# A change to a kernel

A Trainium2 kernel in raw Bass. Each change is traced through the code before it is run; then its result is given, and at the end why.

## The inputs

The reference program's inputs, by name, type and shape:

~~~text
x: float32 [8, 256, 128]
ctx_1024: float32 [8, 64, 128]
mask_1x1xSxS2_fk1: float32 [1, 1, 256, 64]
mask_BxSxS2_bk1: bool [8, 256, 64]
L0_xattn_wq: float32 [128, 128]
L0_xattn_bq: float32 [128]
L0_xattn_wk: float32 [128, 128]
L0_xattn_bk: float32 [128]
L0_xattn_wv: float32 [128, 128]
L0_xattn_bv: float32 [128]
L0_xattn_wo: float32 [128, 128]
L0_xattn_bo: float32 [128]
L0_ffn_n1_w: float32 [128]
L0_ffn_n2_w: float32 [128]
L0_ffn_wq: float32 [128, 128]
L0_ffn_wk: float32 [128, 128]
L0_ffn_wv: float32 [128, 128]
L0_ffn_wo: float32 [128, 128]
L0_ffn_qn_w: float32 [8]
L0_ffn_kn_w: float32 [8]
L0_ffn_gate_w: float32 [4, 128]
L0_ffn_e0_up: float32 [256, 128]
L0_ffn_e0_down: float32 [128, 256]
L0_ffn_e1_w1: float32 [256, 128]
L0_ffn_e1_w2: float32 [256, 128]
L0_ffn_e1_down: float32 [128, 256]
L0_ffn_e2_l1: float32 [256, 128]
L0_ffn_e2_l2: float32 [256, 256]
L0_ffn_e2_l3: float32 [256, 256]
L0_ffn_e2_l4: float32 [128, 256]
L0_ffn_e3_down: float32 [128, 128]
L0_ffn_e3_up: float32 [256, 128]
L0_ffn_e3_out: float32 [128, 256]
L1_xattn_wq: float32 [16, 128, 64]
L1_xattn_bq: float32 [16, 64]
L1_xattn_wk: float32 [16, 128, 64]
L1_xattn_bk: float32 [16, 64]
L1_xattn_wv: float32 [16, 128, 64]
L1_xattn_bv: float32 [16, 64]
L1_xattn_wo: float32 [1024, 128]
L1_xattn_bo: float32 [128]
L1_ffn_gate_w: float32 [128, 8]
L1_ffn_w1: float32 [8, 128, 512]
L1_ffn_w3: float32 [8, 128, 512]
L1_ffn_w2: float32 [8, 512, 128]
L2_xattn_Wq: float32 [128, 128]
L2_xattn_bq: float32 [128]
L2_xattn_Wk: float32 [128, 128]
L2_xattn_bk: float32 [128]
L2_xattn_Wv: float32 [128, 128]
L2_xattn_bv: float32 [128]
L2_xattn_Wo: float32 [128, 128]
L2_xattn_bo: float32 [128]
L2_ffn_Wg: float32 [8, 128]
L2_ffn_W1: float32 [8, 256, 128]
L2_ffn_W2: float32 [8, 256, 128]
L2_ffn_W3: float32 [8, 128, 256]
L3_xattn_w_cq: float32 [128]
L3_xattn_b_cq: float32 []
L3_xattn_w_c: float32 [128]
L3_xattn_b_c: float32 []
L3_xattn_w_q: float32 [128]
L3_xattn_b_q: float32 []
L3_xattn_W_l: float32 [128, 512]
L3_xattn_b_l: float32 [128]
L3_ffn_gate_w: float32 [64, 128]
L3_ffn_gate_bias: float32 [64]
L3_ffn_eg_w: float32 [64, 64, 128]
L3_ffn_eu_w: float32 [64, 64, 128]
L3_ffn_ed_w: float32 [64, 128, 64]
L3_ffn_sg_w: float32 [128, 128]
L3_ffn_su_w: float32 [128, 128]
L3_ffn_sd_w: float32 [128, 128]
~~~

## The kernel

This version passes the check below. Parts that the changes do not touch are left out, as marked.

~~~python
from contextlib import ExitStack
import concourse.bass as bass
from concourse import mybir
F32 = mybir.dt.float32
F32R = mybir.dt.float32r
BF16 = mybir.dt.bfloat16
U8 = mybir.dt.uint8
ALU = mybir.AluOpType
ACT = mybir.ActivationFunctionType
X = mybir.AxisListType.X
P = 128
B, S, D = 8, 256, 128
KEYS = 64
TILES = B * S // P
TPB = S // P
HEADS = 16
HD = D // HEADS
GROUP = 4
GROUPS = TILES // GROUP
BIG = 1.0e30
EPS_LN, EPS_RMS = 1.0e-5, 1.1920929e-07
KEEP = 32
def wait(eng, sem, value):
    if not isinstance(value, int) or value > 0:
        eng.wait_ge(sem, value)
def ds(i, n):
    return bass.ds(i * n, n)
# ... lines 28 to 30 left out
    def sb(self, name, shape, dt=F32):
        return self.stack.enter_context(self.nc.sbuf_tensor(self.tag + name, shape, dt))
    def ps(self, name, cols=512):
        return self.stack.enter_context(self.nc.psum_tensor(self.tag + name, [P, cols], F32))
    def sem(self, name):
        handle = self.stack.enter_context(self.nc.semaphore(self.tag + name))
        if self.tag:
            SPENT.append(handle.num)
        return handle
# ... lines 40 to 52 left out
def normalise(nc, tag, src, ident, root, out_T, center=True, second=None, out_natural=None, channel_scale=1.0,
# ... lines 54 to 56 left out
    with ExitStack() as stack:
# ... lines 58 to 65 left out
        ps_t = [m.ps(f"ps_t{i}") for i in range(2)]
        E = gate_w.shape[1] if gate_w is not None else 0
# ... lines 68 to 198 left out
HG = 4
ROWS = 3 * HG * HD
SUBSETS = HEADS // HG
PAIR = TPB * P
NA = 8 * HD + 8
def keep_busy(nc, bank, ones, times):
    for _ in range(times):
# ... lines 206 to 226 left out
        for row, part in ((0, 0), (32, 0 if out is self.q else 1), (64, 1 if out is self.q else 0)):
# ... lines 228 to 234 left out
def open_small(nc, tag, x, ident, root, zT, w, st, ctx2T, groupmask, takes, loads=None, arrived=None, ident_loaded=None,
               first=None):
# ... lines 237 to 244 left out
        ps_t = [m.ps(f"ps_t{i}") for i in range(2)]
# ... lines 246 to 254 left out
        cols = lambda g: slice(g * 512, (g + 1) * 512)
# ... lines 256 to 447 left out
def attend_small(nc, tag, x, w, st, ident, ident_r, groupmask, scale, ones_b, mask=None, loads=None):
    RING = 3
# ... lines 450 to 452 left out
        mx = [m.sb(f"mx{i}", [P, TPB, HEADS]) for i in range(2)]
        pT = [m.sb(f"pT{i}", [P, 8, PAIR]) for i in range(2)]
        rden = [m.sb(f"rden{i}", [P, 2, 8]) for i in range(2)]
        on = [m.sb(f"on{i}", [P, D]) for i in range(2)]
        onT = [m.sb(f"onT{i}", [P, P]) for i in range(2)]
        ps_s = [m.ps(f"ps_s{i}") for i in range(2)]
        ps_t = [m.ps(f"ps_t{i}") for i in range(RING)]
        ps_o = m.ps("ps_o")
# ... lines 461 to 467 left out
        cols = lambda b: slice(b * PAIR, (b + 1) * PAIR)
# ... lines 469 to 536 left out
            def project(n):
                pe.wait_ge(onT_ready, n + 1)
                nc.tensor.matmul(ps_w[:, 0:P], onT[n % 2][:, :], w["wo"][:, :], start=True, stop=True)\
                    .then_inc(w_done, 1)
# ... lines 541 to 643 left out
            def add(n):
                dve.wait_ge(w_done, n + 1)
                dve.wait_ge(bias_added, n + 1)
                nc.vector.tensor_tensor(x[:, n, :], x[:, n, :], ps_w[:, 0:P], ALU.add).then_inc(x_done, 1)
# ... lines 648 to 686 left out
def attend_wide(nc, tag, x, w, zT, kT_all, vT_all, ident, neg, ident_b, loads=None):
    scale = 0.125
    with ExitStack() as stack:
# ... lines 690 to 695 left out
        mx = [m.sb(f"mx{i}", [P, HEADS]) for i in range(2)]
        den = [m.sb(f"den{i}", [P, HEADS]) for i in range(2)]
        pT = [m.sb(f"pT{i}", [P, 8, P]) for i in range(2)]
        ps_q = m.ps("ps_q", 1024)
        ps_s = m.ps("ps_s", 1024)
        ps_t = m.ps("ps_t", 1024)
        ps_v = m.ps("ps_v", 512)
        ps_o = m.ps("ps_o", 512)
# ... lines 704 to 809 left out
        def _(dve):
            def step(t, r, b):
# ... lines 812 to 833 left out
                if live(t, 4):
                    dve.wait_ge(o_done, t - 3)
                    dve.wait_ge(bias_added, t - 3)
                    row = x[:, bass.ds(t - 4, 1), :].rearrange("p a b -> p (a b)")
                    nc.vector.tensor_tensor(row, row, ps_o[:, 0:D], ALU.add).then_inc(x_done, 1)
            rotate(dve, step)
def project_self(nc, tag, w, zT, ident, q_all, k_all, v_all, eps_tile):
    HALF = TILES // 2
    with ExitStack() as stack:
# ... lines 843 to 848 left out
        ps_t = {n: [m.ps(f"ps_{n}{i}") for i in range(2)] for n in "qk"}
# ... lines 850 to 854 left out
        flat = lambda half: ms[:, half.start:half.stop, :].rearrange("p a b -> p (a b)")
# ... lines 856 to 858 left out
        def _(pe):
            def project(t):
                if t >= 2:
                    pe.wait_ge(ms_ready, t - 1)
                nc.tensor.matmul(ps_p[t % 2][:, 0:3 * D], zT[:, t * P:(t + 1) * P], w["wqkv"][:, :],
                                 start=True, stop=True).then_inc(p_done, 1)
# ... lines 865 to 882 left out
        def _(act):
# ... lines 884 to 893 left out
            def high(t):
# ... lines 895 to 923 left out
        def _(dve):
# ... lines 925 to 932 left out
            def low(t):
                dve.wait_ge(high_ready, t + 1)
                for n in "qk":
                    r = low_rows[n]
                    part = out_of[n][r, t, :, :].rearrange("p g c -> p (g c)")
# ... lines 938 to 949 left out
def attend_self(nc, tag, x2, w, q_all, k_all, v_all, ident, groupmask, causal, ident_b):
    scale = float(HD) ** -0.5
    NA = 8 * HD + 8
    CH = 12
    with ExitStack() as stack:
        m = Memory(nc, stack, tag)
        qs = [m.sb(f"qs{i}", [ROWS, HEADS // HG, P], F32R) for i in range(2)]
        keys = m.sb("keys", [ROWS, TPB, HEADS // HG, P])
# ... lines 958 to 960 left out
        mx = [m.sb(f"mx{i}", [P, 4]) for i in range(2)]
        pT = [m.sb(f"pT{i}", [P, 4, P]) for i in range(2)]
        rden = m.sb("rden", [P, 2, 8])
        on = m.sb("on", [P, D])
        onT = m.sb("onT", [P, P])
        ps_s = [m.ps(f"ps_s{i}") for i in range(2)]
        ps_t = [m.ps(f"ps_t{i}") for i in range(2)]
        ps_o = [m.ps(f"ps_o{i}") for i in range(2)]
# ... lines 969 to 1019 left out
        def _(pool):
            def fill(b):
# ... lines 1022 to 1030 left out
                for kb in range(2):
                    out = vaug[kb][:, :, :].rearrange("p a (h c) -> p (a h) c", c=NA + HD)[:, :, 0:HD]
                    src = v_all[:, bass.ds(b * 2 + kb, 1), :].rearrange("p a (h d) -> p (a h) d", d=HD)
# ... lines 1034 to 1039 left out
        def _(pe):
            def step(n, r, b):
                if alive(n, 0):
# ... lines 1043 to 1050 left out
                    if r < 4:
                        keys = kbd[:, 4 * r:4 * r + 4, 0:P]
                        out3 = out[:, :].rearrange("p (h k) -> p h k", k=P)
                        diag, heads = out3, 4
                    else:
                        keys = kbd[:, 2 * (r - 4):2 * (r - 4) + 2, :]
# ... lines 1057 to 1094 left out
        def _(act):
            def step(n, r, b):
                if alive(n, 2):
                    act.wait_ge(t_done, n - 1)
                    wait(act, pv_done, n - 3)
                    nc.scalar.activation(pT[r % 2][:, :, :].rearrange("p a b -> p (a b)"), ps_t[r % 2][:, :],
                                         ACT.Copy).then_inc(pT_ready, 1)
                if alive(n, 0):
                    act.wait_ge(sub_done, n + 1)
                    nc.scalar.activation(sm[r % 3][:, :], sm[r % 3][:, :], ACT.Exp, scale=scale).then_inc(p_ready, 1)
                if found := finishing(TURN, r, b):
# ... lines 1106 to 1108 left out
                    nc.scalar.activation(onT[:, :], ps_w[:, 0:P], ACT.Copy).then_inc(onT_ready, 1)
            rotate_chunks(act, step, 8)
        @block.vector
        def _(dve):
# ... lines 1113 to 1115 left out
            for kb in range(2):
                ones = vaug[kb][:, :, 0:8 * (NA + 1)].rearrange("p a (h c) -> p a h c", c=NA + 1)
# ... lines 1118 to 1123 left out
            def step(n, r, b):
                if alive(n, 0):
                    heads = 4 if r < 4 else 2
                    dve.wait_ge(s_done, n + 1)
# ... lines 1128 to 1131 left out
                    nc.vector.tensor_tensor(sm[r % 3][:, :].rearrange("p (h k) -> p h k", h=heads), s3,
                                            mx[r % 2][:, 0:heads].unsqueeze(2).broadcast_to([P, heads, 512 // heads]),
                                            ALU.subtract).then_inc(sub_done, 1)
                if found := finishing(NORMALISE, r, b):
# ... lines 1136 to 1140 left out
                    dve.drain()
                    nc.vector.tensor_tensor(on[:, :].rearrange("p (a h d) -> p a h d", a=2, d=HD),
                                            halves[:, :, 0:8 * HD].rearrange("p a (h d) -> p a h d", d=HD),
                                            rden[:, :, :].unsqueeze(3).broadcast_to([P, 2, 8, HD]), ALU.mult)\
                        .then_inc(on_ready, 1)
                if found := finishing(ADD, r, b):
                    par, tile = found
                    dve.wait_ge(w_done, tile + 1)
# ... lines 1149 to 1309 stand in the diff
    rest, key = m.sb("g_rest", sh), m.sb("g_key", sh)
    mx, s1, s2 = m.sb("g_mx", [P, TILES]), m.sb("g_s1", [P, TILES]), m.sb("g_s2", [P, TILES])
    wide = lambda t: t[:, :].unsqueeze(2).broadcast_to(sh)
    ranks = rank[:, 0:E].unsqueeze(1).broadcast_to(sh)
    def first_of_max(values, out):
        nc.vector.tensor_reduce(mx[:, :], values, X, ALU.max)
        dve.drain()
        nc.vector.tensor_tensor(key[:, :, :], values, wide(mx), ALU.is_equal)
# ... lines 1318 to 1325 left out
    nc.vector.tensor_tensor(e[:, :, :], L[:, :, :], wide(mx), ALU.subtract).then_inc(dve_sem, 1)
# ... lines 1327 to 1346 left out
    last = nc.vector.tensor_tensor(G[:, :, :], sel[:, :, :], wide(s2), ALU.mult)
# ... lines 1348 to 1350 left out
class StreamedExperts:
    NAMES = ("w1", "w3", "w2")
    def __init__(self, nc, m, zero, E, NF, w1, w3, w2):
        self.nc, self.zero, self.E, self.NF, self.src = nc, zero, E, NF, (w1, w3, w2)
        slots = lambda n, dt: [m.sb(f"{n}_{i}", [P, NF * P], dt) for i in range(2)]
        self.raw = {n: slots(n, F32) for n in self.NAMES}
        self.high = {n: slots(n + "h", F32R) for n in self.NAMES}
        self.low = {n: slots(n + "l", F32R) for n in self.NAMES}
        self.loaded = [m.sem(f"w_loaded{i}") for i in range(2)]
        self.low_made = m.sem("low_made")
    def load(self, sp, p, e):
        for name, src in zip(self.NAMES, self.src):
            sp.dma_start(self.raw[name][e][:, :], src[bass.ds(p * 2 + e, 1)].rearrange("a p n -> p (a n)"))\
                .then_inc(self.loaded[e], 16)
    def split_step(self, pool, e, i):
        name = self.NAMES[i % 3]
        raw, high, low = (w[name][e][:, :] for w in (self.raw, self.high, self.low))
# ... lines 1368 to 1372 left out
        last = self.nc.gpsimd.tensor_tensor(low, raw, high, ALU.subtract)
# ... lines 1374 to 1387 left out
def experts_gated(nc, tag, x, z, L, rank, weights, ident, gates_dram, room, then_load=None):
    E, NF = weights.E, weights.NF
    U = 2 * GROUPS * NF
    K = 2 * GROUPS
    RING = 4
# ... lines 1393 to 1402 left out
    with ExitStack() as stack:
# ... lines 1404 to 1413 left out
        ps_a = [m.ps(f"ps_a{i}") for i in range(2)]
        ps_b = [m.ps(f"ps_b{i}") for i in range(2)]
        ps_y = [m.ps(f"ps_y{i}") for i in range(2)]
        ps_t = [m.ps(f"ps_t{i}") for i in range(2)]
# ... lines 1418 to 1431 left out
        def _(sp):
            def fetch_gate(p, k):
                src = gates_dram[bass.ds(p * 2 + k // GROUPS, 1), k % GROUPS * 512:(k % GROUPS + 1) * 512]
# ... lines 1435 to 1456 left out
            def add(p, k):
                pool.wait_ge(scale_done, p * K + k + 1)
                cols = slice(k % GROUPS * 512, (k % GROUPS + 1) * 512)
                nc.gpsimd.tensor_tensor(room[:, cols], room[:, cols], scaled[k % 2][:, :], ALU.add).then_inc(summed, 1)
# ... lines 1461 to 1533 left out
        def _(act):
# ... lines 1535 to 1544 left out
            def high(p, u):
# ... lines 1546 to 1598 left out
BATCH = 3
# ... lines 1600 to 1603 left out
class SortedWeights:
    RAW = 4
    def __init__(self, nc, m, NF, w1, w3, w2):
        self.nc, self.NF, self.src = nc, NF, (w1, w3, w2)
        self.F = NF * P
        self.span = 2 * self.F
        self.raw = [m.sb(f"raw{i}", [P, 3 * self.F]) for i in range(self.RAW)]
        self.high, self.low, self.down = (m.sb(n, [P, SORT_E * self.span], F32R) for n in ("high", "low", "down"))
        self.loaded = [m.sem(f"loaded{i}") for i in range(self.RAW)]
        self.high_made, self.low_made = m.sem("high_made"), m.sem("low_made")
    def load(self, sp, e):
        for i, src in enumerate(self.src):
# ... lines 1616 to 1624 left out
    def views(self, e):
        raw = self.raw[e % self.RAW]
        cols = slice(e * self.span, (e + 1) * self.span)
# ... lines 1628 to 1630 left out
    def make_high(self, act, e):
        up, down, high, _, down_high, _ = self.views(e)
        act.wait_ge(self.loaded[e % self.RAW], 48 * (e // self.RAW + 1))
        self.nc.scalar.activation(high, up, ACT.Copy)
        self.nc.scalar.activation(down_high, down, ACT.Copy).then_inc(self.high_made, 1)
    def make_low(self, dve, e):
        up, down, high, low, down_high, down_low = self.views(e)
        dve.wait_ge(self.high_made, e + 1)
        self.nc.vector.tensor_tensor(low, up, high, ALU.subtract)
        self.nc.vector.tensor_tensor(down_low, down, down_high, ALU.subtract).then_inc(self.low_made, 1)
def experts_sorted(nc, tag, x, L, rank, sort, weights, ident, rows, drams, prefilled, signals, then_load=None):
    NF, F = weights.NF, weights.F
    E = SORT_E
    CELLS = TILES * E
# ... lines 1645 to 1647 left out
    with ExitStack() as stack:
        m = Memory(nc, stack, tag)
        sh = [P, TILES, E]
        first, second, rest, key, place = (m.sb(n, sh) for n in ("first", "second", "rest", "key", "place"))
        chosen = m.sb("chosen", sh, BF16)
        mx1, mx2, top, share1, share2 = (m.sb(n, [P, TILES]) for n in ("mx1", "mx2", "top", "share1", "share2"))
# ... lines 1654 to 1667 left out
        part = [m.sb(f"part{i}", [P, D]) for i in range(2)]
# ... lines 1669 to 1683 left out
        ps_r, ps_c = ps_z[:, 0:CELLS], ps_y[:, 0:CELLS]
# ... lines 1685 to 1696 left out
        def _(sp):
# ... lines 1698 to 1707 left out
            for g in range(GROUPS):
                for k in range(PICKS):
                    first_row = k * B * S + g * GROUP * P
                    src = y_dram[first_row:first_row + GROUP * P, :].rearrange("(t p) d -> p t d", p=P)
# ... lines 1712 to 1743 left out
        def _(pe):
            pe.wait_ge(chosen_ready, 1)
            cells = chosen[:, :, :].rearrange("p t e -> p (t e)")
            nc.tensor.matmul(ps_c, sort["ones"], cells, start=True, stop=True)
            nc.tensor.matmul(ps_r, sort["upper"], cells, start=True, stop=False, skip_group_check=True)
            for t in range(1, TILES):
                last = nc.tensor.matmul(ps_r[:, t * E:], sort["ones"], cells[:, 0:CELLS - t * E], start=False,
                                        stop=t == TILES - 1, skip_group_check=True)
# ... lines 1752 to 1779 left out
            def down(j, off):
# ... lines 1781 to 1783 left out
                for f in range(NF):
                    hh, hl = (t[j % 2][:, f * P:(f + 1) * P] for t in (h_high, h_low))
                    both, one = (weights.down[:, bass.ds(off + f * 2 * D, n)] for n in (2 * D, D))
# ... lines 1787 to 1841 left out
        def _(dve):
            wide = lambda t: t[:, :].unsqueeze(2).broadcast_to(sh)
# ... lines 1844 to 1937 left out
def experts_mixed(nc, tag, x, x2, w, zT, L, rank):
    HID = ("a0", "a1", "u0", "u1", "b0", "b1", "g0", "v0", "g1", "v1", "c0", "c1", "d0", "p0", "p1")
    ORDER = HID[:13] + ("y0", "p0", "p1", "y1", "y2", "y3")
    ACT_OPS = ("a0", "a1", "u0", "u1", "b0", "b1", "g0", "g1", "c0", "c1", "d0", "p0", "p1")
    NB = 5
# ... lines 1943 to 1946 left out
    with ExitStack() as stack:
# ... lines 1948 to 1957 left out
        bank = {n: ps_h[i % NB] for i, n in enumerate(HID)}
# ... lines 1959 to 2001 left out
        def _(act):
            act.wait_ge(logits_shifted, 1)
            e_flat = gate_exp[:, :, :].rearrange("p a b -> p (a b)")
            nc.scalar.activation(e_flat, e_flat, ACT.Exp).then_inc(gates_exp, 1)
# ... lines 2006 to 2013 left out
        def _(dve):
            top2_gates(nc, m, dve, gates_exp, logits_shifted, L, gate_exp, G, 4, rank, 1.0e-8)
            def group(g):
# ... lines 2017 to 2025 left out
                for e in range(4):
                    dve.wait_ge(down_done, g * 4 + e + 1)
                    for j in range(GROUP):
                        row = x2[:, bass.ds(g * GROUP + j, 1), KEEP:D].rearrange("p a b -> p (a b)")
                        last = nc.vector.scalar_tensor_tensor(
                            out=row, in0=ps_y[e % 2][:, j * D + KEEP:(j + 1) * D],
                            scalar=G[:, bass.ds(g * GROUP + j, 1), e], in1=row, op0=ALU.mult, op1=ALU.add)
                    last.then_inc(added, 1)
                    dve.drain()
            first_then_others(dve, group)
            nc.vector.tensor_tensor(x[:, :, :], x[:, :, :], x2[:, :, :], ALU.add)
class ManyExperts:
    PIECES = 4
# ... lines 2039 to 2067 stand in the diff
    BLOCKS = (E * W) // P + 1
    SHARED = BLOCKS - 1
    PAIRS = E // 2
    SLOTS = 4
    SENTINEL = 3.0e38
    turned_gates = room[0:E, :]
    with ExitStack() as stack:
        m = Memory(nc, stack, tag)
        s = [m.sb(f"s{i}", [P, 512]) for i in range(3)]
        h = [m.sb(f"h{i}", [P, 512]) for i in range(3)]
        h_parts = [[m.sb(f"h_{part}{i}", [P, 512], F32R) for part in ("high", "low")] for i in range(3)]
        y = m.sb("y", [P, 512])
        gate = [m.sb(f"gate{i}", [P, 512]) for i in range(SLOTS)]
# ... lines 2081 to 2087 stand in the diff
        ps_b = [m.ps(f"ps_b{i}") for i in range(3)]
        ps_g = m.ps("ps_g")
        ps_y = m.ps("ps_y")
        gate_loaded = [m.sem(f"gate_loaded{i}") for i in range(SLOTS)]
        gates_stored = [m.sem(f"gates_stored{g}") for g in range(GROUPS)]
        (scores_ready, gates_ready, gates_turned, gates_out, a_done, b_done, s_ready, h_ready, g_ready, high_ready,
         low_ready, down_done, y_out, y_turned, added) = (m.sem(n) for n in (
             "scores_ready", "gates_ready", "gates_turned", "gates_out", "a_done", "b_done", "s_ready", "h_ready",
# ... lines 2096 to 2114 left out
        def _(sp):
            def fetch(g, pair):
                for e in range(2):
                    src = gates_dram[2 * pair + e:2 * pair + e + 1, ds(g, 512)].partition_broadcast(W)
                    sp.dma_start(gate[pair % SLOTS][e * W:(e + 1) * W, :], src).then_inc(gate_loaded[pair % SLOTS], 16)
            def group(g):
                for pair in range(PAIRS):
                    if pair >= SLOTS or not isinstance(g, int):
                        sp.wait_ge(g_ready, g * PAIRS + pair - SLOTS + 1)
# ... lines 2124 to 2131 left out
        def _(pe):
# ... lines 2133 to 2140 left out
            def step(n, c, g):
                if alive(n, 0):
# ... lines 2143 to 2146 left out
                    for bank, w, done in ((ps_a, weights.gate, a_done), (ps_b, weights.up, b_done)):
                        three_passes(nc, bank[c % 3][:, :], [part[:, cols] for part in w], rhs).then_inc(done, 1)
# ... lines 2149 to 2165 left out
        def _(act):
# ... lines 2167 to 2185 left out
            def high(n, c, g, lag):
# ... lines 2187 to 2206 left out
        def _(dve):
            flat = lambda a: a.rearrange("p a b -> p (a b)")
# ... lines 2209 to 2244 left out
            def step(n, c, g):
                if alive(n, 0):
                    dve.wait_ge(s_ready, n + 1)
                    dve.wait_ge(b_done, n + 1)
# ... lines 2249 to 2251 left out
                if alive(n, 1):
                    k, _ = of(c, g, 1)
                    dve.wait_ge(high_ready, n)
                    nc.vector.tensor_tensor(h_parts[k % 3][1][:, :], h[k % 3][:, :], h_parts[k % 3][0][:, :],
                                            ALU.subtract).then_inc(low_ready, 1)
# ... lines 2257 to 2264 left out
def arrive(nc, sem, value):
    with nc.Block() as block:
        @block.sync
        def _(sp):
            sp.wait_ge(sem, value)
def build(nc, A, out):
    with ExitStack() as top:
        m = Memory(nc, top)
        x = m.sb("x", [P, TILES, D])
        zT = m.sb("zT", [P, TILES * P])
        ident = m.sb("ident", [P, P])
# ... lines 2276 to 2278 left out
        until = m.sb("until", [P, SORT_E, SORT_E])
        starts = m.sb("starts", [1, BLOCKS])
        blank = m.sb("blank", [P, ROW])
        prefilled = m.sem("prefilled")
        groupmask = m.sb("groupmask", [ROWS, HG])
        ones = m.sb("ones", [1, P])
        zero = m.sb("zero", [P, 1])
# ... lines 2286 to 2292 stand in the diff
        two_way = {n: m.sb("L3" + n, sh) for n, sh in (
            ("w_cq", [P, 1]), ("w_c", [P, 1]), ("w_q", [P, 1]), ("b_cq", [P, 1]), ("b_c", [P, 1]), ("b_q", [P, 1]),
            ("wl", [P, 4, D]), ("b_l", [P, D]))}
        gate1, gate2 = m.sb("gate1", [P, 8]), m.sb("gate2", [P, 8])
        gate3 = m.sb("gate3", [P, 64])
        bias3 = m.sb("bias3", [P, 64])
        x_loaded = [m.sem(f"x_loaded{g}") for g in range(GROUPS)]
        ident_loaded, soonest_loaded, first_loaded, soon_loaded, later_loaded = (m.sem(n) for n in (
            "ident_loaded", "soonest_loaded", "first_loaded", "soon_loaded", "later_loaded"))
        stored = m.sem("stored")
        sorted_dram = [nc.dram_tensor(f"sorted{i}", (BLOCKS * P, ROW), F32).ap() for i in range(1)]
        y_dram = [nc.dram_tensor(f"sorted_y{i}", (PICKS * B * S, D), F32).ap() for i in range(1)]
        drams = list(zip(sorted_dram, y_dram))
        signals = [(m.sem(f"scattered{i}"), [m.sem(f"y_stored{i}_{r}") for r in range(4)]) for i in range(1)]
# ... lines 2307 to 2309 left out
        gates_dram = nc.dram_tensor("gates_by_expert", (64, B * S), F32).ap()
# ... lines 2311 to 2343 left out
        ctx_rows = mf.sb("ctx_rows", [P, B * KEYS // P, D])
        whole = lambda tile: tile[tuple(slice(None) for _ in tile.shape)]
        soonest = [(ctx_rows, A["ctx"].rearrange("(t p) d -> p t d", p=P)), (small0["wk"], A["L0wk"]),
                   (small0["bk"], A["L0bk"]), (small0["wq"], A["L0wq"]), (small0["bq"], A["L0bq"])]
        first = [(t, A["L0" + k]) for k, t in small0.items() if k in ("wv", "bv")]
        first += [(takes, A["takes"]), (eye2, A["eye2"]), (mask0, A["mask0"].rearrange("(t p) k -> p t k", p=P)),
                  (groupmask, A["groupmask"]), (causal, A["causal"]), (upper, A["upper"]),
# ... lines 2351 to 2357 stand in the diff
        later += [(gate2, A["gate2"]), (gate3, A["gate3"]), (bias3, A["bias3"])]
        with nc.Block() as block:
            @block.sync
            def _(sp):
                for g in range(GROUPS):
                    tiles = slice(g * GROUP, (g + 1) * GROUP)
                    sp.dma_start(x[:, tiles, :], A["x"].rearrange("(t p) d -> p t d", p=P)[:, tiles, :])\
                        .then_inc(x_loaded[g], 16)
                    if g == 0:
                        sp.dma_start(ident[:, :], A["ident"]).then_inc(ident_loaded, 16)
            @block.scalar
            def _(act):
                for tile, src in soonest:
                    act.dma_start(tile[tuple(slice(None) for _ in tile.shape)], src).then_inc(soonest_loaded, 16)
# ... lines 2372 to 2381 left out
        def load(tiles, loaded, blanks=()):
            def program(sp):
                for tile, src in tiles:
                    sp.dma_start(whole(tile), src).then_inc(loaded, 16)
                for dram in blanks:
                    sp.dma_start(dram.rearrange("(b p) c -> p b c", p=P),
                                 blank[:, :].unsqueeze(1).broadcast_to([P, BLOCKS, ROW])).then_inc(prefilled, 16)
            return program
        idn = ident[:, :]
# ... lines 2391 to 2440 left out
        with ExitStack() as stack:
            mw = Memory(nc, stack, "w1_")
            weights = SortedWeights(nc, mw, 4, A["L1w1"], A["L1w3"], A["L1w2"])
# ... lines 2444 to 2455 left out
        many = ManyExperts(nc, m, 66 * 64, A["L3eg"], A["L3eu"], A["L3ed"])
        with ExitStack() as stack:
            mw = Memory(nc, stack, "w2_")
            weights = StreamedExperts(nc, mw, zero[:, 0:1], 8, 2, A["L2w1"], A["L2w3"], A["L2w2"])
            z = [mw.sb(n, [P, TILES * P], F32R) for n in ("z_high", "z_low")]
            normalise(nc, "n7_", x, idn, root_ln, zT, gate_w=gate2, logits=logits[8], then=ACT.Exp, parts=z,
                      loads=weights.first_loads, meanwhile=weights.first_splits)
            experts_gated(nc, "e2_", x, z, logits[8], rank, weights, idn, gates_dram, zT,
                          lambda sp: many.load_piece(sp, 0))
# ... lines 2465 to 2471 stand in the diff
        experts_many(nc, "e3_", x, z, logits[64], bias3[:, :], many, idn,
                     gates_dram, zT)
        finish()
def lay_out(i):
    import numpy as np
    c = lambda a: np.ascontiguousarray(a)
    rows = lambda v: c(np.broadcast_to(v.reshape(1, -1), (P, v.size)))
# ... lines 2479 to 2541 left out
~~~

## The check

Each version is built for the chip and then run in the instruction-level simulator with its race detector on. The run must end, and the outputs must be finite and agree with the reference within bounds. A version can fail by a data race, a semaphore race, a deadlock, NaN or inf, wrong values, a read of memory that it has not written, or a refusal by the build. The simulator fills memory that was never written with NaN and refuses most reads of bytes that still belong to an earlier tile.

## Change 1, to the kernel above

~~~diff
--- before.py
+++ after.py
@@ -1149,161 +1149,206 @@
                     row = x2[:, bass.ds(tile, 1), KEEP:D].rearrange("p a b -> p (a b)")
                     nc.vector.tensor_tensor(row, row, ps_w[:, P + KEEP:2 * P], ALU.add).then_inc(x_done, 1)
             rotate_chunks(dve, step, 8)
-def attend_two_way(nc, tag, x, w, zT, ctxT, ctx_nat, ident, ones, many):
+def attend_two_way(nc, tag, x, w, zT, ctxT, ctx2, ident, many):
+    PAIRS = B // 2
+    W = 2 * S
     with ExitStack() as stack:
         m = Memory(nc, stack, tag)
-        R = m.sb("R", [P, B * KEYS + KEYS])
-        qrow = m.sb("qrow", [P, B * KEYS])
+        many.second_room(m)
+        R = m.sb("R", [P, B * KEYS])
         wq_bc = m.sb("wq_bc", [P, P])
         const = m.sb("const", [P, 1])
-        NS = 4
-        seqs = range(NS)
-        a = [m.sb(f"a{i}", [P, TPB, KEYS]) for i in seqs]
-        mx = [m.sb(f"mx{i}", [P, TPB]) for i in seqs]
-        rs = [m.sb(f"rs{i}", [P, TPB]) for i in seqs]
-        aT = [m.sb(f"aT{i}", [KEYS, S]) for i in seqs]
-        row = [m.sb(f"row{i}", [1, S]) for i in seqs]
-        one = [m.sb(f"one{i}", [1, 2]) for i in seqs]
-        c2q = [m.sb(f"c2q{i}", [P, S]) for i in seqs]
-        prod = [m.sb(f"prod{i}", [P, S]) for i in seqs]
-        tmp = [m.sb(f"tmp{i}", [P, S]) for i in seqs]
-        q2c = [m.sb(f"q2c{i}", [P, 1]) for i in seqs]
-        w14 = [m.sb(f"w14{i}", [P, D]) for i in seqs]
-        ps_s = [m.ps(f"ps_s{i}") for i in seqs]
-        ps_a = [m.ps(f"ps_a{i}") for i in seqs]
-        ps_c, ps_q = ps_a, ps_s[NS - 1]
-        (wq_ready, qrow_done, set_up, s_done, sub_done, exp_done, a_ready, a_turned, aT_ready,
-         row_sub, row_exp, row_ready, c_done, c2q_ready, ready, o_done, x_done, bias_added) = (m.sem(n) for n in (
-             "wq_ready", "qrow_done", "set_up", "s_done", "sub_done", "exp_done", "a_ready",
-             "a_turned", "aT_ready", "row_sub", "row_exp", "row_ready", "c_done", "c2q_ready", "ready",
-             "o_done", "x_done", "bias_added"))
+        pick = m.sb("pick", [B, B, P])
+        a = m.sb("a", [P, TILES, KEYS])
+        mx, mxc, rs = (m.sb(n, [P, TILES]) for n in ("mx", "mxc", "rs"))
+        aT = m.sb("aT", [P, B * P])
+        row = m.sb("row", [B, S])
+        top, total = m.sb("top", [B, 1]), m.sb("total", [B, 1])
+        tmp = m.sb("tmp", [P, W])
+        q2c = m.sb("q2c", [P, 2])
+        w14 = [m.sb(f"w14{i}", [P, 2, D]) for i in range(2)]
+        prod = [m.sb(f"prod{i}", [P, W]) for i in range(2)]
+        c2q = [m.sb(f"c2q{i}", [P, W]) for i in range(2)]
+        ps_s = [m.ps(f"ps_s{i}") for i in range(2)]
+        ps_t = [m.ps(f"ps_t{i}") for i in range(2)]
+        ps_x, ps_b, ps_c, ps_o = (m.ps(n) for n in ("ps_x", "ps_b", "ps_c", "ps_o"))
+        spread_in, turned_in, out_in = (ps_b, ps_s[0]), ((ps_c, ps_s[1]), (ps_x, ps_t[1])), (ps_o, ps_t[0])
+        (wq_ready, set_up, pick_ready, s_done, mx_ready, sub_done, exp_done, a_ready, a_turned, aT_ready, mx_turned,
+         row_sub, row_exp, row_ready, b_done, w14_ready, c_done, c2q_ready, prod_ready, o_done, x_done, bias_added) = (
+             m.sem(n) for n in (
+                 "wq_ready", "set_up", "pick_ready", "s_done", "mx_ready", "sub_done", "exp_done", "a_ready", "a_turned",
+                 "aT_ready", "mx_turned", "row_sub", "row_exp", "row_ready", "b_done", "w14_ready", "c_done",
+                 "c2q_ready", "prod_ready", "o_done", "x_done", "bias_added"))
         block = stack.enter_context(nc.Block())
+        half_tiles = lambda h: slice(h * TILES // 2, (h + 1) * TILES // 2)
+        pair_cols = lambda p: slice(p * W, (p + 1) * W)
+        by_tile = lambda cols, j: cols.rearrange("p (i j c) -> p i j c", j=TPB, c=P)[:, :, j, :]
+        one_tile = lambda bank: bank[:, 0:2 * P].rearrange("p (i c) -> p i c", c=P)
         block.sync(many.loads)
         @block.gpsimd
         def _(pool):
-            for i in range(B // NS):
-                for t in range(i * NS * TPB, (i + 1) * NS * TPB):
-                    last = nc.gpsimd.tensor_tensor(x[:, t, :], x[:, t, :], w["b_l"][:, :], ALU.add)
-                last.then_inc(bias_added, 1)
-                for piece in (2 * i, 2 * i + 1):
-                    many.make_low(pool, piece)
+            many.make_low(pool, 0)
+            for t in range(TILES):
+                nc.gpsimd.tensor_tensor(x[:, t, :], x[:, t, :], w["b_l"][:, :], ALU.add).then_inc(bias_added, 1)
+            for piece in range(1, many.PIECES):
+                many.make_low(pool, piece)
         @block.tensor
         def _(pe):
             pe.wait_ge(wq_ready, 1)
-            nc.tensor.matmul(ps_q[:, :], wq_bc[:, :], ctxT[:, :], start=True, stop=True).then_inc(qrow_done, 1)
+            for h in range(2):
+                keys = ctxT[:, h * B * KEYS // 2:(h + 1) * B * KEYS // 2].rearrange("p (b k) -> p b k", k=KEYS)
+                nc.tensor.matmul(ps_s[h][:, :].rearrange("p (b j k) -> p b j k", j=TPB, k=KEYS), wq_bc[:, :],
+                                 keys.unsqueeze(2).broadcast_to([P, B // 2, TPB, KEYS]), start=True, stop=False,
+                                 skip_group_check=True)
             pe.wait_ge(set_up, 1)
-            for i in range(B // NS):
-                for r in seqs:
-                    wait(pe, x_done, (i - 1) * NS + r + 1)
+            for h in range(2):
+                for i in range(TILES // 2):
+                    t = h * TILES // 2 + i
+                    b = t // TPB
+                    last = nc.tensor.matmul(ps_s[h][:, i * KEYS:(i + 1) * KEYS], zT[:, t * P:(t + 1) * P],
+                                            R[:, b * KEYS:(b + 1) * KEYS], start=False, stop=True, skip_group_check=True)
+                last.then_inc(s_done, 1)
+            pe.wait_ge(mx_ready, 2)
+            for j in range(TPB):
+                last = nc.tensor.transpose(ps_x[0:B, j * P:(j + 1) * P],
+                                           mxc[:, :].rearrange("p (b j) -> p j b", j=TPB)[:, j, :], ident)
+            last.then_inc(mx_turned, 1)
+            for h in range(2):
+                pe.wait_ge(a_ready, h + 1)
+                for i in range(B // 2):
+                    b = h * B // 2 + i
+                    last = nc.tensor.transpose(ps_t[h][:, i * P:(i + 1) * P],
+                                               a[:, TPB * b:TPB * b + TPB, :].rearrange("p j k -> p (j k)"), ident)
+                last.then_inc(a_turned, 1)
+            def spread_rows(p):
+                if p == 0:
+                    pe.wait_ge(pick_ready, 1)
+                    pe.wait_ge(row_ready, 1)
+                wait(pe, w14_ready, p - 1)
+                for i in range(2):
+                    last = nc.tensor.matmul(spread_in[p % 2][:, i * S:(i + 1) * S], pick[:, 2 * p + i, :], row[:, :],
+                                            start=True, stop=True)
+                last.then_inc(b_done, 1)
+            def mix_keys(p):
+                pe.wait_ge(aT_ready, 1 if p == 0 else 2)
+                wait(pe, c2q_ready, p - 1)
+                wait(pe, prod_ready, TPB * (p - 1))
+                for i in range(2):
+                    b = 2 * p + i
                     for j in range(TPB):
-                        last = nc.tensor.matmul(ps_s[r][:, j * P:(j + 1) * P], zT[:, (i * NS + r) * S + j * P:(i * NS + r) * S + (j + 1) * P],
-                                                R[:, bass.ds((i * NS + r) * KEYS, 2 * KEYS)], start=True, stop=True)
-                    last.then_inc(s_done, 1)
-                for r in seqs:
-                    pe.wait_ge(a_ready, i * NS + r + 1)
-                    for j in range(TPB):
-                        nc.tensor.transpose(ps_a[r][0:1, S + j * P:S + (j + 1) * P], mx[r][:, j:j + 1], ident)
-                    for j in range(TPB):
-                        last = nc.tensor.transpose(ps_a[r][0:KEYS, j * P:(j + 1) * P], a[r][:, j, :], ident)
-                    last.then_inc(a_turned, 1)
-                for r in seqs:
-                    pe.wait_ge(aT_ready, i * NS + r + 1)
-                    pe.wait_ge(row_sub, i * NS + r + 1)
-                    nc.tensor.matmul(ps_c[r][:, 0:S], ctx_nat[:, i * NS + r, :], aT[r][:, :], start=True, stop=True)
-                    pe.wait_ge(row_ready, i * NS + r + 1)
-                    nc.tensor.matmul(ps_c[r][:, S:2 * S], ones, row[r][:, :], start=True, stop=True)\
-                        .then_inc(c_done, 1)
-                for r in seqs:
-                    pe.wait_ge(ready, i * NS + r + 1)
-                    for j in range(TPB):
-                        cols = slice(j * P, (j + 1) * P)
-                        out = ps_s[r][:, S + j * P:S + (j + 1) * P]
-                        nc.tensor.matmul(out, zT[:, (i * NS + r) * S + j * P:(i * NS + r) * S + (j + 1) * P], w14[r][:, :], start=True, stop=False)
-                        nc.tensor.matmul(out, c2q[r][:, cols], w["wl"][:, 1, :], start=False, stop=False)
-                        last = nc.tensor.matmul(out, prod[r][:, cols], w["wl"][:, 2, :], start=False, stop=True)
-                    last.then_inc(o_done, 1)
+                        half = slice(j * KEYS, (j + 1) * KEYS)
+                        last = nc.tensor.matmul(turned_in[p % 2][j][:, i * P:(i + 1) * P], ctx2[half, b, :],
+                                                aT[half, b * P:(b + 1) * P], start=True, stop=True)
+                last.then_inc(c_done, 1)
+            def project(p):
+                wait(pe, x_done, p - 1)
+                pe.wait_ge(c2q_ready, p + 1)
+                pe.wait_ge(w14_ready, p + 1)
+                pe.wait_ge(prod_ready, TPB * (p + 1))
+                for i in range(2 * TPB):
+                    out, cols = out_in[p % 2][:, i * D:(i + 1) * D], slice(i * P, (i + 1) * P)
+                    t = 2 * TPB * p + i
+                    nc.tensor.matmul(out, zT[:, t * P:(t + 1) * P], w14[p % 2][:, i // TPB, :], start=True, stop=False)
+                    nc.tensor.matmul(out, c2q[p % 2][:, cols], w["wl"][:, 1, :], start=False, stop=False)
+                    last = nc.tensor.matmul(out, prod[p % 2][:, cols], w["wl"][:, 2, :], start=False, stop=True)
+                last.then_inc(o_done, 1)
+            pe.wait_ge(row_sub, 1)
+            for p in range(PAIRS + 1):
+                if p < PAIRS:
+                    mix_keys(p)
+                    spread_rows(p)
+                if p > 0:
+                    project(p - 1)
         @block.scalar
         def _(act):
-            for i in range(B // NS):
-                for r in seqs:
-                    act.wait_ge(sub_done, i * NS + r + 1)
-                    flat = a[r][:, :, :].rearrange("p a b -> p (a b)")
-                    nc.scalar.activation(flat, flat, ACT.Exp).then_inc(exp_done, 1)
-                for r in seqs:
-                    act.wait_ge(a_turned, i * NS + r + 1)
-                    nc.scalar.activation(aT[r][:, :], ps_a[r][0:KEYS, 0:S], ACT.Copy).then_inc(aT_ready, 1)
-                    act.wait_ge(row_sub, i * NS + r + 1)
-                    nc.scalar.activation(row[r][:, :], row[r][:, :], ACT.Exp).then_inc(row_exp, 1)
-                many.make_high(act, 2 * i + 1)
-                for r in seqs:
-                    act.wait_ge(c_done, i * NS + r + 1)
-                    nc.scalar.activation(c2q[r][:, :], ps_c[r][:, 0:S], ACT.Copy).then_inc(c2q_ready, 1)
-                if i < B // NS - 1:
-                    many.make_high(act, 2 * i + 2)
+            nc.scalar.activation(pick[:, :, :], ident[0:B, 0:B].unsqueeze(2).broadcast_to([B, B, P]), ACT.Copy)\
+                .then_inc(pick_ready, 1)
+            for h in range(2):
+                act.wait_ge(sub_done, h + 1)
+                flat = a[:, half_tiles(h), :].rearrange("p t k -> p (t k)")
+                nc.scalar.activation(flat, flat, ACT.Exp).then_inc(exp_done, 1)
+            act.wait_ge(row_sub, 1)
+            nc.scalar.activation(row[:, :], row[:, :], ACT.Exp).then_inc(row_exp, 1)
+            for h in range(2):
+                act.wait_ge(a_turned, h + 1)
+                nc.scalar.activation(aT[:, h * B * P // 2:(h + 1) * B * P // 2], ps_t[h][:, :], ACT.Copy)\
+                    .then_inc(aT_ready, 1)
+            def turned_keys(p):
+                wait(act, o_done, p - 1)
+                for j in range(TPB):
+                    act.wait_ge(prod_ready, TPB * p + j + 1)
+                    last = nc.scalar.activation(by_tile(c2q[p % 2][:, :], j), one_tile(turned_in[p % 2][j]), ACT.Copy)
+                last.then_inc(c2q_ready, 1)
+            many.make_high(act, 1)
+            for p in range(PAIRS):
+                turned_keys(p)
+                if p == 1:
+                    many.make_high(act, 2)
+            many.make_high(act, 3)
         @block.vector
         def _(dve):
-            nc.vector.tensor_copy(wq_bc[:, :], w["w_q"][:, 0:1].broadcast_to([P, P]))
-            nc.vector.tensor_tensor(const[:, :], w["b_q"][:, 0:1], w["b_c"][:, 0:1], ALU.add).then_inc(wq_ready, 1)
-            nc.vector.tensor_scalar(R[:, 0:B * KEYS], ctxT[:, :], w["w_cq"][:, 0:1], w["w_c"][:, 0:1],
-                                    ALU.mult, ALU.add)
-            nc.vector.memset(R[:, B * KEYS:], 0.0)
+            nc.vector.tensor_copy(wq_bc[:, :], w["w_q"][:, 0:1].broadcast_to([P, P])).then_inc(wq_ready, 1)
+            nc.vector.tensor_tensor(const[:, :], w["b_q"][:, 0:1], w["b_c"][:, 0:1], ALU.add)
+            nc.vector.tensor_scalar(R[:, :], ctxT[:, :], w["w_cq"][:, 0:1], w["w_c"][:, 0:1], ALU.mult, ALU.add)\
+                .then_inc(set_up, 1)
             dve.drain()
             nc.vector.tensor_tensor(const[:, :], const[:, :], w["b_cq"][:, 0:1], ALU.add)
+            wide = lambda tile, h: tile[:, half_tiles(h)].unsqueeze(2).broadcast_to([P, TILES // 2, KEYS])
+            for h in range(2):
+                dve.wait_ge(s_done, h + 1)
+                scores = ps_s[h][:, :].rearrange("p (t k) -> p t k", k=KEYS)
+                nc.vector.tensor_reduce(mx[:, half_tiles(h)], scores, X, ALU.max)
+                dve.drain()
+                nc.vector.tensor_scalar(mxc[:, half_tiles(h)], mx[:, half_tiles(h)], const[:, 0:1], None, ALU.add)\
+                    .then_inc(mx_ready, 1)
+                dve.drain()
+                nc.vector.scalar_tensor_tensor(out=a[:, half_tiles(h), :], in0=scores, scalar=const[:, 0:1],
+                                               in1=wide(mxc, h), op0=ALU.add, op1=ALU.subtract).then_inc(sub_done, 1)
+            def normalise_keys(h):
+                dve.wait_ge(exp_done, h + 1)
+                nc.vector.reduce_sum(rs[:, half_tiles(h)], a[:, half_tiles(h), :], X)
+                dve.drain()
+                nc.vector.reciprocal(rs[:, half_tiles(h)], rs[:, half_tiles(h)])
+                dve.drain()
+                nc.vector.tensor_tensor(a[:, half_tiles(h), :], a[:, half_tiles(h), :], wide(rs, h), ALU.mult)\
+                    .then_inc(a_ready, 1)
+            dve.wait_ge(mx_turned, 1)
+            nc.vector.tensor_reduce(top[:, :], ps_x[0:B, 0:S], X, ALU.max)
             dve.drain()
-            dve.wait_ge(qrow_done, 1)
-            nc.vector.tensor_scalar(qrow[:, :], ps_q[:, :], const[:, 0:1], None, ALU.add).then_inc(set_up, 1)
+            nc.vector.tensor_scalar(row[:, :], ps_x[0:B, 0:S], top[:, 0:1], None, ALU.subtract).then_inc(row_sub, 1)
+            normalise_keys(0)
+            dve.wait_ge(row_exp, 1)
+            nc.vector.reduce_sum(total[:, :], row[:, :], X)
             dve.drain()
-            for i in range(B // NS):
-                for r in seqs:
-                    dve.wait_ge(s_done, i * NS + r + 1)
-                    nc.vector.tensor_tensor(a[r][:, :, :],
-                                            ps_s[r][:, 0:S].rearrange("p (j k) -> p j k", k=P)[:, :, 0:KEYS],
-                                            qrow[:, ds(i * NS + r, KEYS)].unsqueeze(1).broadcast_to([P, TPB, KEYS]),
-                                            ALU.add)
-                    dve.drain()
-                    nc.vector.tensor_reduce(mx[r][:, :], a[r][:, :, :], X, ALU.max)
-                    dve.drain()
-                    nc.vector.tensor_tensor(a[r][:, :, :], a[r][:, :, :],
-                                            mx[r][:, :].unsqueeze(2).broadcast_to([P, TPB, KEYS]), ALU.subtract)\
-                        .then_inc(sub_done, 1)
-                for r in seqs:
-                    dve.wait_ge(exp_done, i * NS + r + 1)
-                    nc.vector.reduce_sum(rs[r][:, :], a[r][:, :, :], X)
-                    dve.drain()
-                    nc.vector.reciprocal(rs[r][:, :], rs[r][:, :])
-                    dve.drain()
-                    nc.vector.tensor_tensor(a[r][:, :, :], a[r][:, :, :],
-                                            rs[r][:, :].unsqueeze(2).broadcast_to([P, TPB, KEYS]), ALU.mult)\
-                        .then_inc(a_ready, 1)
-                for r in seqs:
-                    dve.wait_ge(aT_ready, i * NS + r + 1)
-                    nc.vector.tensor_reduce(one[r][:, 0:1], ps_a[r][0:1, S:2 * S], X, ALU.max)
-                    dve.drain()
-                    nc.vector.tensor_scalar(row[r][:, :], ps_a[r][0:1, S:2 * S], one[r][:, 0:1], None, ALU.subtract)\
-                        .then_inc(row_sub, 1)
-                for r in seqs:
-                    dve.wait_ge(row_exp, i * NS + r + 1)
-                    nc.vector.reduce_sum(one[r][:, 1:2], row[r][:, :], X)
-                    dve.drain()
-                    nc.vector.reciprocal(one[r][:, 1:2], one[r][:, 1:2])
-                    dve.drain()
-                    nc.vector.tensor_scalar(row[r][:, :], row[r][:, :], one[r][:, 1:2], None, ALU.mult)\
-                        .then_inc(row_ready, 1)
-                for r in seqs:
-                    dve.wait_ge(c2q_ready, i * NS + r + 1)
-                    nc.vector.tensor_tensor(tmp[r][:, :], zT[:, ds(i * NS + r, S)], ps_c[r][:, S:2 * S], ALU.mult)
-                    dve.drain()
-                    nc.vector.reduce_sum(q2c[r][:, :], tmp[r][:, :], X)
-                    dve.drain()
-                    nc.vector.scalar_tensor_tensor(out=w14[r][:, :], in0=w["wl"][:, 3, :], scalar=q2c[r][:, 0:1],
-                                                   in1=w["wl"][:, 0, :], op0=ALU.mult, op1=ALU.add)
-                    nc.vector.tensor_tensor(prod[r][:, :], zT[:, ds(i * NS + r, S)], c2q[r][:, :], ALU.mult).then_inc(ready, 1)
-                dve.wait_ge(bias_added, i + 1)
-                for r in seqs:
-                    dve.wait_ge(o_done, i * NS + r + 1)
-                    xs = x[:, bass.ds((i * NS + r) * TPB, TPB), :]
-                    nc.vector.tensor_tensor(xs, xs, ps_s[r][:, S:2 * S].rearrange("p (j d) -> p j d", d=D), ALU.add)\
-                        .then_inc(x_done, 1)
+            nc.vector.reciprocal(total[:, :], total[:, :])
+            dve.drain()
+            nc.vector.tensor_scalar(row[:, :], row[:, :], total[:, 0:1], None, ALU.mult).then_inc(row_ready, 1)
+            normalise_keys(1)
+            def add(p):
+                dve.wait_ge(o_done, p + 1)
+                dve.wait_ge(bias_added, 2 * TPB * (p + 1))
+                xs = x[:, 2 * TPB * p:2 * TPB * (p + 1), :]
+                nc.vector.tensor_tensor(xs, xs, out_in[p % 2][:, :].rearrange("p (t d) -> p t d", d=D), ALU.add)\
+                    .then_inc(x_done, 1)
+            for p in range(PAIRS):
+                dve.wait_ge(c_done, p + 1)
+                wait(dve, o_done, p - 1)
+                for j in range(TPB):
+                    nc.vector.tensor_tensor(by_tile(prod[p % 2][:, :], j), by_tile(zT[:, pair_cols(p)], j),
+                                                   one_tile(turned_in[p % 2][j]), ALU.mult).then_inc(prod_ready, 1)
+                dve.wait_ge(b_done, p + 1)
+                nc.vector.tensor_tensor(tmp[:, :], zT[:, pair_cols(p)], spread_in[p % 2][:, :], ALU.mult)
+                dve.drain()
+                nc.vector.reduce_sum(q2c[:, :], tmp[:, :].rearrange("p (b s) -> p b s", s=S), X)
+                dve.drain()
+                for i in range(2):
+                    last = nc.vector.scalar_tensor_tensor(out=w14[p % 2][:, i, :], in0=w["wl"][:, 3, :],
+                                                          scalar=q2c[:, i:i + 1], in1=w["wl"][:, 0, :],
+                                                          op0=ALU.mult, op1=ALU.add)
+                last.then_inc(w14_ready, 1)
+                if p > 0:
+                    add(p - 1)
+            add(PAIRS - 1)
 def top2_gates(nc, m, dve, act_sem, dve_sem, L, e, G, E, rank, eps, done=None):
     sh = [P, TILES, E]
     sel, pick = m.sb("g_sel", sh), m.sb("g_pick", sh)
@@ -2039,29 +2084,36 @@
     def __init__(self, nc, m, cols, eg, eu, ed):
         self.nc, self.src = nc, (eg, eu, ed)
         self.piece = cols // self.PIECES
-        self.raw = [m.sb(n + "_raw", [P, self.piece]) for n in ("eg", "eu", "ed")]
-        self.loaded, self.high_made, self.low_made = (m.sem(n) for n in ("loaded", "high_made", "low_made"))
+        self.raw = [[m.sb(n + "_raw", [P, self.piece]) for n in ("eg", "eu", "ed")]]
+        self.loaded = [m.sem(f"loaded{i}") for i in range(2)]
+        self.high_made, self.low_made = m.sem("high_made"), m.sem("low_made")
     def make_room(self, m):
         self.gate, self.up, self.down = self.parts = [
             [m.sb(n + part, [P, self.piece * self.PIECES], F32R) for part in ("_high", "_low")]
             for n in ("eg", "eu", "ed")]
+    def second_room(self, m):
+        self.raw.append([m.sb(n + "_raw", [P, self.piece]) for n in ("eg", "eu", "ed")])
     def load_piece(self, sp, i):
-        for raw, src in zip(self.raw, self.src):
-            sp.dma_start(raw[:, :], src[:, bass.ds(i * self.piece, self.piece)]).then_inc(self.loaded, 16)
+        for raw, src in zip(self.raw[i % 2], self.src):
+            sp.dma_start(raw[:, :], src[:, bass.ds(i * self.piece, self.piece)]).then_inc(self.loaded[i % 2], 16)
     def loads(self, sp):
-        for i in range(1, self.PIECES):
-            sp.wait_ge(self.low_made, i)
+        self.load_piece(sp, 1)
+        for i in range(2, self.PIECES):
+            sp.wait_ge(self.low_made, i - 1)
             self.load_piece(sp, i)
     def make_high(self, act, i):
-        act.wait_ge(self.loaded, i * 48 + 48)
-        for raw, (high, _) in zip(self.raw, self.parts):
+        act.wait_ge(self.loaded[i % 2], 48 * (i // 2 + 1))
+        for raw, (high, _) in zip(self.raw[i % 2], self.parts):
             last = self.nc.scalar.activation(high[:, bass.ds(i * self.piece, self.piece)], raw[:, :], ACT.Copy)
         last.then_inc(self.high_made, 1)
     def make_low(self, pool, i):
         pool.wait_ge(self.high_made, i + 1)
-        for raw, (high, low) in zip(self.raw, self.parts):
-            cols = bass.ds(i * self.piece, self.piece)
-            last = self.nc.gpsimd.tensor_tensor(low[:, cols], raw[:, :], high[:, cols], ALU.subtract)
+        part = self.piece // 3
+        for raw, (high, low) in zip(self.raw[i % 2], self.parts):
+            for k in range(3):
+                cols = bass.ds(i * self.piece + k * part, part)
+                last = self.nc.gpsimd.tensor_tensor(low[:, cols], raw[:, k * part:(k + 1) * part], high[:, cols],
+                                                    ALU.subtract)
         last.then_inc(self.low_made, 1)
 def experts_many(nc, tag, x, z, L, bias, weights, ident, gates_dram, room):
     E, W, GRP = 64, 64, 8
@@ -2081,7 +2133,7 @@
         G = m.sb("G", [P, TILES, E])
         grp = m.sb("grp", [P, TILES, 12])
         grp_rest = m.sb("grp_rest", [P, TILES, 12])
-        cand, rest = (raw[:, 0:TILES * (E + 2)].rearrange("p (t e) -> p t e", e=E + 2) for raw in weights.raw[0:2])
+        cand, rest = (raw[:, 0:TILES * (E + 2)].rearrange("p (t e) -> p t e", e=E + 2) for raw in weights.raw[0][0:2])
         top = m.sb("top", [P, TILES, 8])
         den = m.sb("den", [P, TILES])
         ps_a = [m.ps(f"ps_a{i}") for i in range(3)]
@@ -2286,7 +2338,7 @@
         eps = m.sb("eps", [P, 3])
         logits = {E: m.sb(f"logits{E}", [P, TILES, E]) for E in (4, 8)}
         ctxT = m.sb("ctxT", [P, B * KEYS])
-        ctx_nat = m.sb("ctx_nat", [KEYS, B, D])
+        ctx_nat = m.sb("ctx_nat", [P, B, D])
         small2 = {n: m.sb("L2" + n, sh) for n, sh in (
             ("wq", [P, D]), ("wk", [P, D]), ("wv", [P, D]), ("wo", [P, D]), ("bq", [P, 1]), ("bk", [P, 1]),
             ("bv", [P, D]), ("bo", [P, D]))}
@@ -2351,7 +2403,7 @@
                   (mask1, A["mask1"].rearrange("(t p) k -> p t k", p=P)), (small0["wo"], A["L0wo"]),
                   (small0["bo"], A["L0bo"])]
         soon = [(rank, A["rank"]), (until, A["until"].rearrange("p (a b) -> p a b", b=SORT_E)), (starts, A["starts"]),
-                (ctx_nat, A["ctx"].rearrange("(b k) d -> k b d", k=KEYS))]
+                *((ctx_nat[half * KEYS:(half + 1) * KEYS, :, :], A["ctx"].rearrange("(b k) d -> k b d", k=KEYS)) for half in range(2))]
         soon += [(t, A["L0f" + k]) for k, t in self_w.items()] + [(t, A["L1" + k]) for k, t in wide1.items()]
         soon += [(gate1, A["gate1"])]
         later = [(t, A["L2" + k]) for k, t in small2.items()] + [(t, A["L3" + k]) for k, t in two_way.items()]
@@ -2465,7 +2517,7 @@
         clear_spent(nc)
         many.make_room(m)
         normalise(nc, "n8_", x, idn, root_ln, zT, then=ACT.Exp, before=lambda act: many.make_high(act, 0))
-        attend_two_way(nc, "t3_", x, two_way, zT, ctxT, ctx_nat, idn, ones[:, :], many)
+        attend_two_way(nc, "t3_", x, two_way, zT, ctxT, ctx_nat, idn, many)
         z = [m.sb(n, [P, TILES * P], F32R) for n in ("z_high", "z_low")]
         logits[64] = m.sb("logits64", [P, TILES, 64])
         normalise(nc, "n9_", x, idn, root_ln, zT, gate_w=gate3, logits=logits[64], then=ACT.Sigmoid, parts=z)
~~~

### Trace

1. Hunks.
- `attend_two_way` rewritten: all 16 tiles scored in `ps_s[0..1]`, then 4 pairs. Eight PSUM banks: `ps_s`×2, `ps_t`×2, `ps_x`, `ps_b`, `ps_c`, `ps_o`, reused through `spread_in`, `turned_in`, `out_in`. New tiles `pick`, `mxc`, `top`, `total`.
- `ManyExperts`: two raw sets, `loaded[0..1]`, `second_room`, and `make_low` in three parts.
- `experts_many`: `weights.raw[0][0:2]`.
- `ctx_nat` becomes `[P, B, D]`, loaded twice in `soon`.
- The call drops `ones`.

2. The `soon` loads. `load` does `sp.dma_start(whole(tile), src)` on `ctx_nat[half*KEYS:...]`, an access pattern of shape [64, 8, 128] sliced again in full; source `k b d` is [64, 8, 128]. `soon` gains one DMA on `soon_loaded`. The wait on `soon_loaded` is left out, so whether it counts `len(soon)` cannot be read.

3. `ManyExperts`. `piece` = 4224/4 = 1056, `part` = 352, 3×352 = 1056.
- Piece 0 goes to `raw[0]`; `make_high(0)` waits `loaded[0]` ≥ 48.
- Piece 1 goes to `raw[1]` with no wait; its bytes are newly allocated in this block, after the previous block's end.
- Piece 2 waits `low_made` ≥ 1, which implies `high_made` ≥ 1, so `raw[0]` is free; `make_high(2)` waits `loaded[0]` ≥ 96. Piece 3 waits `low_made` ≥ 2 and `loaded[1]` ≥ 96.
- Could 48 be met by a mix of pieces 0 and 2? Piece 2 issues only after `low_made` ≥ 1, which follows the wait for 48.
- Names: `second_room` uses tag `t3_`, so `t3_eg_raw` differs from `eg_raw`.
- Space: +12,672 B for `raw[1]`, +0 per partition for `ctx_nat`. Old local tiles were about 31 KiB (four sets of `a`, `aT`, `row`, `c2q`, `prod`, `tmp`, `w14`, plus `R`, `qrow`); new ones are about 28 KiB (`R` 2K, `pick` 4K, `a` 4K, `aT` 4K, `row` 1K, `tmp` 2K, `w14` 2K, `prod` 4K, `c2q` 4K). Net growth is near 10 KiB; the total cannot be formed from the printed lines.

4. Scores. For each h, the `wq_bc` matmul with `start=True` writes all 512 columns as (b=4, j=2, k=64), setting every written-bit. The tile matmuls with `start=False` add at `i*KEYS`. For t = 8h+i the column block i is (b local = i//2, j = i%2), and `b = t // TPB` agrees: t=9 gives b=4, block 1. `const` is written, drained, rewritten, and read only after the `dve.drain()` following the first `tensor_reduce`. `a = (scores + const) - mxc`, each half guarded by `s_done` h+1, with one PSUM input.

5. Transposes. `mxc` viewed `p j b` at j is [128, 8], going into `ps_x[0:8, j*P:]`; row b holds sequence b. The wait is `mx_ready` ≥ 2. The slice `a[:, 2b:2b+2, :]` transposes to partitions (j k), so `aT[half, b*P:]` holds the keys of tile j, and `ctx2[half, b, :]` starts on the same partition, 0 or 64. The two row tiles write different banks, (`ps_c`, `ps_s[1]`) or (`ps_x`, `ps_t[1]`), which the Trainium skill, "PSUM — Partial Sum Buffer", requires of different row tiles that write at the same time unless software synchronises them.

6. First reuse of each bank.
- `ps_s[1]` in `mix_keys(0)`: the PE has waited `a_ready` ≥ 2, downstream of `sub_done` 2, the last reader.
- `ps_s[0]` in `spread_rows(1)`: the same chain covers it.
- `ps_x` in `mix_keys(1)`: `pe.wait_ge(row_sub, 1)`.
- `ps_t[1]` in `mix_keys(1)` and `ps_t[0]` in `project(1)`: `aT_ready` ≥ 2.

7. Later reuse. `mix_keys(2)` waits `c2q_ready` ≥ 1 and `prod_ready` ≥ 2, both readers of pair 0; `mix_keys(3)` waits ≥ 2 and ≥ 4. `spread_rows(2)` waits `w14_ready` ≥ 1, raised after the drained `tmp` read. `project(2)` waits `x_done` ≥ 1, `project(3)` ≥ 2. Do ACT and DVE read one bank at once? `act.wait_ge(prod_ready, TPB*p+j+1)` puts the copy of bank j after the DVE read of bank j; DVE is then on another bank. `prod` and `w14` rewrites at p=2 wait `o_done` ≥ 1, and so does `c2q` in `turned_keys(2)`.

8. DVE neighbours in the pair loop. `tmp` is written at p+1; its reader `reduce_sum` at p is followed by `dve.drain()`. `q2c` is read as a pointer scalar by two `scalar_tensor_tensor` at p and rewritten at p+1; the `dve.drain()` after the `tmp` write lies between them. `w14` reads `q2c` after a drain. In the setup, the `scalar_tensor_tensor` of h=0 reads `mxc[:, 0:8]` while h=1 writes `mx[:, 8:16]`, which is disjoint. `row` runs `row_sub`, Exp, `row_exp`, sum, drain, reciprocal, drain, scale. `normalise_keys(1)` touches `rs[:, 8:16]`, unlike half 0.

9. `bias_added`. The pool now increments once per tile, 16 times, and `add(p)` waits 4(p+1): 4, 8, 12, 16. Can 4 be reached by other tiles? The Trainium skill, "GPSIMD Engine Reference", says an instruction completes when all eight cores finish and each core serves its own partitions of each instruction in turn, so the fourth increment comes from tile 3. Each add touches a separate tile.

10. Deadlock. PE order: mix0, spread0, mix1, spread1, proj0, mix2, spread2, proj1, mix3, spread3, proj2, proj3.
- DVE p=2 needs `c_done` 3 and `o_done` 1; mix2 follows proj0 and needs only pair-0 signals.
- `add(1)` needs proj1, which needs `c2q_ready` 2, `w14_ready` 2, `prod_ready` 4, all raised at p=1.
- proj2 needs `turned_keys(2)`, behind `make_high(2)`, which needs `low_made` 1 from the pool's first step; that needs only `high_made` 1.
- `make_high(1)` needs the unwaited load. `make_high(3)` needs `low_made` 2, from `make_low(1)` after the bias adds.
- ACT's `row_sub` wait precedes the `a_turned` waits; DVE raises `row_sub` after `mx_turned`, which precedes PE's `a_ready` waits.
No cycle forms.

11. Values and legality. `pick[k, b, :] = ident[k, b]`, so `pick[:, 2p+i, :]` as the stationary operand spreads row 2p+i to all partitions at columns `i*S`, matching `zT[:, pair_cols(p)]` with W = 512. Both spreads use `start=True` and accumulate nothing. `by_tile(..., j)` maps (i, c) to column i·256 + j·128 + c, and `project` tile i reads column block i with `w14[:, i // TPB]`. The three-matmul groups in one bank run one after another, so a later `start=True` clears bits only of finished groups. The broadcast moving operand (dims b, j with step 0, k) and the strided transpose input are new operand forms; the Trainium skill does not say whether they are accepted.

12. Weighing. No printed line gives a certain fault. The riskiest new access is the PE overwrite of `turned_in[p % 2]` while ACT and DVE read it, closed by `wait(pe, c2q_ready, p - 1)` and `wait(pe, prod_ready, TPB * (p - 1))`. Open risks are SBUF growth, the new matmul operand forms and the unseen `soon_loaded` count. The forecast is a pass.

Verdict before the run: it passes the check (chance of passing: 62 in 100).

### Result

The version passed the check.

## Why change 1 passed

A near version failed with a data race:

~~~text
PsumBankConflict: PSUM bank conflict (core 0): PE WRITE(t3_ps_c) and the earlier PE WRITE(t3_ps_c) both use PSUM bank 6, partitions 0-31, and nothing orders them: the earlier instruction is PE instruction #4305 and engine PE is only synchronized with PE instructions through #4298. PSUM collision: two Tensor Engine matmuls from different row tiles (stationary operands at SBUF partitions 0 and 64, tiling mode 64x128) write the same PSUM bank quadrant (partitions 0-127 and 0-127) without ordering. The PE array runs different row tiles of one tiling mode concurrently; on trn2 this is NRT error 1004 (PSUM_COLLISION) at 4 or more fp32 columns per matmul and silently wrong sums at 1-2 columns.
[cut]
~~~

From that version to this one (the hunks that bear on the fault; 8 others are left out):

~~~diff
--- before.py
+++ after.py
@@ -1173,5 +1173,5 @@
         ps_t = [m.ps(f"ps_t{i}") for i in range(2)]
         ps_x, ps_b, ps_c, ps_o = (m.ps(n) for n in ("ps_x", "ps_b", "ps_c", "ps_o"))
-        spread_in, turned_in, out_in = (ps_b, ps_s[0]), (ps_c, ps_s[1]), (ps_o, ps_t[0])
+        spread_in, turned_in, out_in = (ps_b, ps_s[0]), ((ps_c, ps_s[1]), (ps_x, ps_t[1])), (ps_o, ps_t[0])
         (wq_ready, set_up, pick_ready, s_done, mx_ready, sub_done, exp_done, a_ready, a_turned, aT_ready, mx_turned,
          row_sub, row_exp, row_ready, b_done, w14_ready, c_done, c2q_ready, prod_ready, o_done, x_done, bias_added) = (
@@ -1226,12 +1231,12 @@
                 last.then_inc(b_done, 1)
             def mix_keys(p):
-                pe.wait_ge(aT_ready, p // 2 + 1)
+                pe.wait_ge(aT_ready, 1 if p == 0 else 2)
                 wait(pe, c2q_ready, p - 1)
-                wait(pe, prod_ready, p - 1)
+                wait(pe, prod_ready, TPB * (p - 1))
                 for i in range(2):
                     b = 2 * p + i
                     for j in range(TPB):
                         half = slice(j * KEYS, (j + 1) * KEYS)
-                        last = nc.tensor.matmul(turned_in[p % 2][:, i * S + j * P:i * S + (j + 1) * P], ctx2[half, b, :],
+                        last = nc.tensor.matmul(turned_in[p % 2][j][:, i * P:(i + 1) * P], ctx2[half, b, :],
                                                 aT[half, b * P:(b + 1) * P], start=True, stop=True)
                 last.then_inc(c_done, 1)
~~~

The weakest place is the `j` loop of `mix_keys`. `ctx2[half, b, :]` starts at partition 0 for `j` = 0 and at 64 for `j` = 1. The two matmuls therefore use different row tiles, with no wait between them.

In the near version `turned_in` was `(ps_c, ps_s[1])`, one bank per pair, and both wrote `turned_in[p % 2][:, i * S + j * P:...]`. The message names two writes to `t3_ps_c`, bank 6, from stationary operands at partitions 0 and 64, likely the `j` = 0 and `j` = 1 matmuls of pair 0. Their columns were disjoint, which did not help.

The deciding rule is in the Trainium skill, "PSUM — Partial Sum Buffer": different row tiles may not write one bank at the same time, and software must keep them apart. The message agrees, including error 1004 from four fp32 columns up; these matmuls write 128.

The passing version adds no wait between the two. It writes `turned_in[p % 2][j]`, so `ps_c` and `ps_x` take only `j` = 0, and `ps_s[1]` and `ps_t[1]` only `j` = 1. The borrowed banks are freed by `pe.wait_ge(row_sub, 1)` (`ps_x`) and `aT_ready` ≥ 2 at p = 1 (`ps_t[1]`). On the chip: not run.

The trace in hindsight. Step 5 decided it ("different banks"); step 12 ranked the later overwrite of `turned_in` above that risk.

Step 3 is false in its sums. "about 31 KiB": the listed old tiles total 28,928 B, 28.25 KiB. "about 28 KiB": the listed new ones total 27,648 B, 27 KiB. "near 10 KiB": 12,672 − 1,280 = 11,392 B, about 11 KiB.

Step 10, "needs only pair-0 signals": `mix_keys(2)` also waits `aT_ready` ≥ 2, already met at p = 1.

Step 2 rested on the left-out `soon_loaded` wait, and step 3 on an assumed ordering at the previous block's end. The pass settles SBUF space, that wait and the new operand forms for the build and simulator only.

To carry over. When a change moves matmul operands to different start partitions (here 0 and 64), list the PSUM bank each row tile writes and check that two row tiles of one tiling mode never write the same bank quadrant without a wait or an explicit drain between them; disjoint columns of one bank do not separate them.
